# Top-2 routed spiking mixture-of-experts feed-forward layer with sparse event gathers

A Trainium2 kernel in raw Bass, and a series of changes to it. Each change is traced through the code, then its result is given.

The kernel turns `x` into spikes: for eight groups of two token tiles the vector engine makes rates and threshold floors, the tensor engine cumulates and differences them, and the scalar engine copies thresholds and spikes out of PSUM. Active tokens are packed into `SLOTS` = 256 slots, routed to two of eight experts under a capacity, and listed as pairs and events in `slot_map`. Pool gathers the rows of `w1` that the events name; the tensor engine then runs `hidden`, `project` and `combine` over four expert pairs, with weights and activations split into high and low parts. A `verdict` over `faults` decides whether a general path must run. Engines are ordered only by explicit semaphores; the vector engine counts many of its own steps in `vec`.

## The inputs

The reference program's inputs, by name, type and shape:

~~~text
x: float32 [32, 64, 256]
cond_1024: float32 [32, 256]
L0_ffn_router_w: float32 [8, 256]
L0_ffn_w1: float32 [8, 256, 1024]
L0_ffn_w2: float32 [8, 1024, 256]
~~~

## The kernel

This version passes the check below. Parts that the changes do not touch are left out, as marked.

~~~python
from contextlib import ExitStack
import concourse.bass as bass
import numpy as np
from concourse import mybir
F32 = mybir.dt.float32
F32R = mybir.dt.float32r
BF16 = mybir.dt.bfloat16
I32 = mybir.dt.int32
U32 = mybir.dt.uint32
ALU = mybir.AluOpType
ACT = mybir.ActivationFunctionType
AX_X = mybir.AxisListType.X
P = 128
DT = np.float32(0.001)
SPIKE = float(np.float32(1.0) / DT)
TOP_K = 2
CAP_FACTOR = 1.25
HALF_ULP = 2.0 ** -25
RUN_MAX = 0.49
FAR = 4096.0
def adaln_ffn_kernel(nc, x, cond, router_w, w1, w2, out):
    B, T, H = x.shape
    E, _, FFN = w1.shape
    N = B * T
    TILES = N // P
    BPT = P // T
    KC = H // P
    FC = FFN // P
    CAP = max(1, int(CAP_FACTOR * N / E * TOP_K))
    ST = 2
    SLOTS = ST * P
    PAIRS = P
    EVENTS = P
    JM = 8
    D = E // 2
    INFO = PAIRS + JM + 2
    X_MAX = RUN_MAX / (T * float(DT)) - 0.05
    PARTS = ((0, 10), (10, TILES))
    WARM_START = 8
    WARM = (3, 3, 1)
    POOL_TILES = 1
    XG = TILES // 2
    GW = 2 * H
    x_tiles = x.rearrange("(j h) t c -> (h t) j c", h=BPT)
# ... lines 45 to 47 left out
    with ExitStack() as ctx:
        def sb(name, shape, dt=F32):
            return ctx.enter_context(nc.sbuf_tensor(name, shape, dt))
        def psum(name, shape, dt=F32):
            return ctx.enter_context(nc.psum_tensor(name, shape, dt))
        def sem(name):
            return ctx.enter_context(nc.semaphore(name))
# ... lines 55 to 67 left out
        first_two = sb("first_two", [P, TOP_K * E])
        desc = sb("desc", [P, E])
        carry = sb("carry", [P, TILES])
        cond3 = sb("cond3", [3 * B, H])
        theta = sb("theta", [3 * B, H])
        theta_r = sb("theta_r", [3 * B, H])
        theta_hi = sb("theta_hi", [3 * B, H], BF16)
        theta_mid = sb("theta_mid", [3 * B, H], BF16)
        theta3 = sb("theta3", [3 * B, H], BF16)
        in_range = sb("in_range", [3 * B, H])
        spread = sb("spread", [3 * B, B, T], BF16)
        router_rows = sb("router_rows", [E, H])
        routerT = sb("routerT", [P, KC, E])
# ... lines 81 to 84 left out
        RING = 4
        rate = sb("rate", [P, RING, 2, H])
        theta_tok = sb("theta_tok", [P, TILES, H])
        XW = H + 4
# ... lines 89 to 105 left out
        best = sb("best", [P, ST, JM])
        best_at = sb("best_at", [P, ST, JM], U32)
        chosen = sb("chosen", [P, ST, TOP_K * E], BF16)
        token_no = sb("token_no", [P, ST])
        inactive = sb("inactive", [P, ST])
        unused = sb("unused", [P, ST])
        base = sb("base", [P, ST, TOP_K * E])
        rank_s = sb("rank_s", [P, ST, TOP_K * E])
        kept = sb("kept", [P, ST, TOP_K * E])
        routed = sb("routed", [P, ST, 2 * E], BF16)
        pair_at = sb("pair_at", [P, ST, E])
        places = sb("places", [P, ST, 2 * E])
        ev_start = sb("ev_start", [P, ST, E])
        top_sum = sb("top_sum", [P, ST])
# ... lines 120 to 126 left out
        PI = 4
# ... lines 128 to 140 left out
        WR = 4
# ... lines 142 to 159 left out
        NV = 1 + 1 + ST + 1 + 2 * ST * E
# ... lines 161 to 186 left out
        GQ = 4
        NQ = TILES // GQ
        V = 28
# ... lines 190 to 221 left out
        act_set = sem("act_set")
        info_set = sem("info_set")
        prefixed = sem("prefixed")
        slots_set = sem("slots_set")
        slotted = sem("slotted")
        slotted2 = sem("slotted2")
        pair_at_set = sem("pair_at_set")
        pairs_mapped = sem("pairs_mapped")
        compactT = sem("compactT")
        spikesT_out = sem("spikesT_out")
        spikesT_out2 = sem("spikesT_out2")
        informed = sem("informed")
        keyed_mm = sem("keyed_mm")
# ... lines 235 to 285 left out
        CUM = [bank[i] for i in range(3)]
        DIF = [bank[3 + i] for i in range(3)]
        TH = [bank[6 + i] for i in range(2)]
# ... lines 289 to 298 left out
        MAP = [bank[i][:, 0:INFO] for i in (0, 1, 6, 7)]
        OUT = [bank[t][:, 0:H] for t in range(ST)]
        HID = [[bank[2], bank[3]], [bank[4], bank[5]]]
        Y = [bank[6][:, 0:H], bank[7][:, 0:H]]
        CH = FC // 2
# ... lines 304 to 340 left out
        def _(pool):
# ... lines 342 to 357 left out
            g.affine_select(out=step_seq[:, :], in_=step_seq[:, :], compare_op=ALU.not_equal, fill=1.0, base=0,
                            pattern=[[-1, P]], channel_multiplier=1).then_inc(consts, 1)
            pool.wait_ge(consts, 8)
            g.memset(cum_seq[0:T, T:P], 0.0).then_inc(masks, 1)
            g.affine_select(out=step_seq[:, :], in_=step_seq[:, :], compare_op=ALU.not_equal, fill=-1.0, base=1,
                            pattern=[[-1, P]], channel_multiplier=1).then_inc(consts, 1)
            pool.wait_ge(consts, 9)
            g.memset(step_seq[0:T, T:P], 0.0).then_inc(masks, 1)
            g.affine_select(out=ident[:, :], in_=ident[:, :], compare_op=ALU.not_equal, fill=1.0, base=0,
                            pattern=[[-1, P]], channel_multiplier=1).then_inc(masks, 1)
            def numbers(out, pattern, base=0, step=0):
                return g.iota(out, pattern, base=base, channel_multiplier=step,
                              allow_small_or_imprecise_dtypes=True)
            g.memset(zeros_b[:, :], 0.0).then_inc(masks, 1)
            numbers(slot1[:, :], [[1, SLOTS]], 1).then_inc(slot1_set, 1)
            numbers(spikes[:, :, H], [[0, TILES]], step=1).then_inc(masks, 1)
            numbers(spikes[:, :, H + 1], [[1, TILES]]).then_inc(masks, 1)
            g.memset(carry[:, :], 1.0).then_inc(masks, 1)
            g.memset(x_bound[:, :], -X_MAX).then_inc(masks, 1)
            g.memset(before[:, 0:1], 0.0).then_inc(masks, 1)
            numbers(place[:, :], [[1, EVENTS]]).then_inc(masks, 1)
            numbers(eight[:, :], [[1, JM]]).then_inc(masks, 1)
            numbers(part[:, :], [[0, 1]], step=1).then_inc(masks, 1)
            numbers(slot_no[:, :], [[P, ST]], step=1).then_inc(masks, 1)
            numbers(desc[:, :], [[-1, E]], E).then_inc(masks, 1)
            g.memset(first_two[:, :], 0.0).then_inc(consts, 1)
            g.memset(faults[:, 1:2], 0.0).then_inc(masks, 1)
            for e in range(E):
                g.memset(slot_map[:, :, e, INFO - 1:INFO], float(e % 2 * H) - FAR).then_inc(masks, 1)
            pool.wait_ge(consts, 10)
            g.memset(first_two[:, 0:1], 1.0).then_inc(masks, 1)
            g.memset(first_two[:, E + 1:E + 2], 1.0).then_inc(masks, 1)
            pool.wait_ge(slot1_set, 1)
            for k in range(KC):
                g.affine_select(out=key_diag[:, k, :], in_=slot1[:, k * P:(k + 1) * P], compare_op=ALU.is_equal,
                                fill=0.0, base=0, pattern=[[-1, P]], channel_multiplier=1).then_inc(masks, 1)
            for d in range(D):
                g.memset(w1_got[:, d, :], 0.0).then_inc(cleared, 1)
            pool.wait_ge(cleared, D)
            pool.wait_ge(slots_set, 2)
            for j in range(TILES - POOL_TILES, TILES):
                g.tensor_scalar(to_slot[:, j, :], slot1[:, :], slot_of[:, j:j + 1], None, ALU.is_equal).then_inc(slotted2, 1)
            def split_w2(e):
                pool.wait_ge(w2_hi_set, e + 1)
                if e >= 2:
                    pool.wait_ge(y_ready, e - 1)
                g.tensor_tensor(w2_lo[:, e % 2, :, :], w2_sb[:, e % WR, :, :], w2_hi[:, e % 3, :, :],
                                ALU.subtract).then_inc(w2_lo_set[e], 1)
            def map_pairs(e):
                for t in range(ST):
                    ins = g.tensor_scalar(slot_map[:, t, e, 0:PAIRS], slot1[:, 0:PAIRS], pair_at[:, t, e:e + 1],
                                          None, ALU.is_equal)
                ins.then_inc(pairs_mapped, 1)
            def gather(d):
                pool.wait_ge(indexed, d + 1)
                g.indirect_dma_start(
                    out=w1_got[:, d, :], out_offset=None, in_=w1_rows[:, :],
                    in_offset=bass.IndirectOffsetOnAxis(ap=w1_index[:, d:d + 1], axis=0),
                    bounds_check=E * H - 1, oob_is_err=False, compute_op=ALU.bypass).then_inc(w1_in[d], 16)
            split_w2(0)
            pool.wait_ge(pair_at_set, 1)
            for e in range(1, 4):
                map_pairs(e)
            gather(0)
            map_pairs(4)
            map_pairs(5)
            gather(1)
            map_pairs(6)
            map_pairs(7)
            gather(2)
            gather(3)
            split_w2(3)
            split_w2(5)
            pool.wait_ge(copied, 16)
            for t in range(ST):
                pool.wait_ge(out_set, t + 1)
                g.indirect_dma_start(
                    out=out_rows[:, :], out_offset=bass.IndirectOffsetOnAxis(ap=out_index[:, t:t + 1], axis=0),
                    in_=ffn_out[:, t, :], in_offset=None, bounds_check=N - 1, oob_is_err=False,
                    compute_op=ALU.add).then_inc(added, 16)
            pool.wait_ge(added, 16 * ST)
        MASKS = 30
        @block.tensor
        def _(pe):
            def keep_warm(n):
                for _ in range(n):
                    nc.tensor.matmul(bank[2][:, 0:4 * P], ones_b[:, :],
                                     ones_b[:, :].unsqueeze(1).to_broadcast([P, 4, P]), start=True, stop=True)
            def spread_theta(g):
                if g >= 2:
                    pe.wait_ge(theta_out, g - 1)
                for i in range(2):
                    j = 2 * g + i
                    mm = nc.tensor.matmul(TH[g % 2][:, i * H:(i + 1) * H],
                                          spread[:, BPT * j:BPT * (j + 1), :].rearrange("k b t -> k (b t)"),
                                          theta3[:, :], start=True, stop=True)
                mm.then_inc(thetas, 1)
            def cumulate(g):
                pe.wait_ge(rates, g + 1)
                if g >= 3:
                    pe.wait_ge(floored, g - 2)
                nc.tensor.matmul(CUM[g % 3][:, 0:GW], cum_seq[:, :],
                                 rate[:, g % RING, :, :].rearrange("p j c -> p (j c)"),
                                 start=True, stop=True).then_inc(cums, 1)
            def difference(g):
                pe.wait_ge(floored, g + 1)
                if g == 2:
                    pe.wait_ge(router_out, 1)
                if g >= 3:
                    pe.wait_ge(counted, 2 * (g - 2))
                nc.tensor.matmul(DIF[g % 3][:, 0:GW], step_seq[:, :],
                                 floors[:, g % RING, :, :].rearrange("p j c -> p (j c)"),
                                 start=True, stop=True).then_inc(diffs, 1)
            def count_active(part):
                lo, hi = PARTS[part]
                pe.wait_ge(act_set, part + 1)
                pe.wait_ge(masks, MASKS)
                if part == 0:
                    pe.wait_ge(theta_out, XG)
                nc.tensor.matmul(within_ps[:, lo:hi], cum_tile[:, :], active[:, lo:hi], start=True, stop=True)
                nc.tensor.matmul(total_ps_s[:, lo:hi], ones_b[:, :], active[:, lo:hi], start=True, stop=True).then_inc(prefixed, 1)
            pe.wait_ge(ones_set, 1)
            keep_warm(WARM_START)
            pe.wait_ge(few_in, 16)
            pe.wait_ge(masks, 6)
            for k in range(KC):
                mm = nc.tensor.transpose(bank[5][:, k * E:(k + 1) * E], router_rows[:, k * P:(k + 1) * P], ident[0:E, 0:E])
            mm.then_inc(router_t, 1)
            keep_warm(4)
            pe.wait_ge(theta_set, 1)
            spread_theta(0)
            spread_theta(1)
            for g in range(XG):
                cumulate(g)
                if g + 2 < XG:
                    spread_theta(g + 2)
                if g:
                    difference(g - 1)
            count_active(0)
            difference(XG - 1)
            def compact_tile(j):
                if j < TILES - POOL_TILES:
                    pe.wait_ge(slotted, j + 1)
                else:
                    pe.wait_ge(slotted2, j + 1 - (TILES - POOL_TILES))
                for k in range(KC):
                    mm = nc.tensor.matmul(slotsT_ps[k], spikes[:, j, k * P:(k + 1) * P], to_slot[:, j, :],
                                          start=(j == 0), stop=(j == TILES - 1))
                return mm
# ... lines 507 to 512 left out
            pe.wait_ge(router3_set, 1)
            pe.wait_ge(info_set, len(PARTS))
            def take_info(t):
                for j in range(TILES):
                    mm = nc.tensor.matmul(info_ps[:, t, :], to_slot[:, j, t * P:(t + 1) * P], spikes[:, j, H:H + 3],
                                          start=(j == 0), stop=(j == TILES - 1))
                mm.then_inc(informed, 1)
# ... lines 520 to 533 left out
            def count_slots(dst, src):
                for t in range(ST):
                    mm = nc.tensor.matmul(dst[:, t, :], cum_tile[:, :], src[:, t, :], start=True, stop=(t == 0))
                    for before_t in range(t):
                        mm = nc.tensor.matmul(dst[:, t, :], ones_b[:, :], src[:, before_t, :],
                                              start=False, stop=(before_t == t - 1))
                return mm
            pe.wait_ge(chose, TOP_K)
            count_slots(rank_ps_s, chosen).then_inc(ranked, 1)
            nc.tensor.matmul(place_ps[:, 0, :], ones_b[:, :], zeros_b[:, :], start=True, stop=False)
            pe.wait_ge(routes, 1)
# ... lines 545 to 548 left out
                    nc.tensor.matmul(place_ps[:, t, 1::2], ones_b[:, :], routed[:, u, 0::2],
                                     start=False, stop=False, skip_group_check=True)
                mm = nc.tensor.matmul(place_ps[:, t, :], cum_tile[:, :], routed[:, t, :], start=False, stop=True)
            mm.then_inc(placed, 1)
            def make_map(d):
                n = 0
                for e in (2 * d, 2 * d + 1):
                    pe.wait_ge(maps_set, e + 1)
                    if e:
                        pe.wait_ge(pairs_mapped, e)
                    for edge in (from_start, from_end):
                        for t in range(ST):
                            mm = nc.tensor.matmul(MAP[d], edge[:, t, e, :], slot_map[:, t, e, :],
                                                  start=(n == 0), stop=(n == 4 * ST - 1))
                            n += 1
                mm.then_inc(mapped, 1)
            def take_pairs():
                pe.wait_ge(info_set2, 1)
                for e in range(E):
                    for t in range(ST):
                        mm = nc.tensor.matmul(pair_ps[:, e, :], slot_map[:, t, e, 0:PAIRS], pair_info[:, t, :, e],
                                              start=(t == 0), stop=(t == ST - 1))
                mm.then_inc(pair_mm, 1)
            def hidden(d):
                pe.wait_ge(w1_in[d], 16)
                pe.wait_ge(map_out, d + 1)
                for half in range(2):
                    if d >= 2:
                        pe.wait_ge(h_done, 4 * (d - 2) + 2 + half + 1)
                    for i in range(CH):
                        f = half * CH + i
                        mm = nc.tensor.matmul(HID[d % 2][half][:, i * PAIRS:(i + 1) * PAIRS],
                                              w1_got[:, d, f * P:(f + 1) * P], ev_pair[:, d, :], start=True, stop=True)
                    mm.then_inc(h_ready, 1)
            def project(e):
                d = e // 2
                if e >= 2:
                    pe.wait_ge(y_set, e - 1)
                    if e % 2:
                        pe.wait_ge(y_hi_set, d)
                else:
                    pe.wait_ge(map_out, 3 + e)
                pe.wait_ge(w2_hi_set, e + 1)
                for f in range(FC):
                    if f % CH == 0:
                        pe.wait_ge(h_done, 4 * d + f // CH + 1)
                    nc.tensor.matmul(Y[e % 2], hT_hi[:, d % 2, f, :], w2_hi[:, e % 3, f, :],
                                     start=(f == 0), stop=False)
                pe.wait_ge(w2_lo_set[e], 1)
                for f in range(FC):
                    nc.tensor.matmul(Y[e % 2], hT_hi[:, d % 2, f, :], w2_lo[:, e % 2, f, :],
                                     start=False, stop=False)
                for f in range(FC):
                    if f % CH == 0:
                        pe.wait_ge(h_lo_set, 2 * d + f // CH + 1)
                    mm = nc.tensor.matmul(Y[e % 2], hT_lo[:, d % 2, f, :], w2_hi[:, e % 3, f, :],
                                          start=False, stop=(f == FC - 1))
                mm.then_inc(y_ready, 1)
            def combine(d):
                pe.wait_ge(paired, d + 1)
                if d == D - 1:
                    pe.wait_ge(y_set, 2 * d + 2)
                    for t in range(ST):
                        nc.tensor.matmul(OUT[t], to_out[:, d, t * P:(t + 1) * P].bitcast(F32), y[:, d % 2, :],
                                         start=False, stop=True).then_inc(combined, 1)
                    return
                pe.wait_ge(y_hi_set, d + 1)
                for t in range(ST):
                    nc.tensor.matmul(OUT[t], to_out[:, d, t * P:(t + 1) * P], y_hi[:, d % 2, :],
                                     start=(d == 0), stop=False)
                pe.wait_ge(y_lo_set, d + 1)
                for t in range(ST):
                    nc.tensor.matmul(OUT[t], to_out[:, d, t * P:(t + 1) * P], y_lo[:, d % 2, :],
                                     start=False, stop=False).then_inc(combined, 1)
            for d in range(D - 1):
                make_map(d)
                keep_warm(WARM[d])
            hidden(0)
            project(0)
            make_map(D - 1)
            take_pairs()
            for d in range(D):
                if d + 1 < D:
                    hidden(d + 1)
                project(2 * d + 1)
                if d + 1 < D:
                    project(2 * d + 2)
                combine(d)
            pe.wait_ge(summed_up, 1)
            nc.tensor.matmul(verdict_ps, fine_sum[:, :], carry_f[:, :], start=True, stop=True).then_inc(verdict_mm, 1)
            pe.wait_ge(added, 16 * ST)
            pe.wait_ge(verdict_set, 1)
            with pe.If(pe.value_load(verdict[0:1, 0:1]) != P * NV):
                pe.sem_inc(y_mm, 1)
# ... lines 643 to 682 left out
        def _(act):
            act.dma_start(router_rows[:, :], router_w).then_inc(few_in, 16)
            def take_theta(g):
                act.wait_ge(thetas, g + 1)
                nc.scalar.copy(theta_tok[:, 2 * g:2 * g + 2, :].rearrange("p j c -> p (j c)"), TH[g % 2][:, 0:GW]).then_inc(theta_out, 1)
            def take_spikes(g):
                act.wait_ge(diffs, g + 1)
                for i in range(2):
                    j = 2 * g + i
                    nc.scalar.activation(spikes[:, j, 0:H], DIF[g % 3][:, i * H:(i + 1) * H], ACT.Copy,
                                         accum_out=count[:, j:j + 1]).then_inc(counted, 1)
# ... lines 694 to 701 left out
            def round_w2(e):
                act.wait_ge(w2_in[e], 16)
                if e >= 3:
                    act.wait_ge(y_ready, e - 2)
                nc.scalar.copy(w2_hi[:, e % 3, :, :], w2_sb[:, e % WR, :, :]).then_inc(w2_hi_set, 1)
            def take_map(d):
                act.wait_ge(info_out, d + 1)
                nc.scalar.copy(ev_pair[:, d, :], MAP[d][:, 0:PAIRS]).then_inc(map_out, 1)
            def gelu(d):
                if d >= 2:
                    act.wait_ge(y_ready, 2 * (d - 1))
                for dst in (hT_hi, hT):
                    for half in range(2):
                        act.wait_ge(h_ready, 2 * d + half + 1)
                        nc.scalar.activation(dst[:, d % 2, half * CH:(half + 1) * CH, :].rearrange("p f n -> p (f n)"),
                                             HID[d % 2][half][:, 0:CH * PAIRS], ACT.Gelu, scale=SPIKE).then_inc(h_done, 1)
            round_w2(0)
            round_w2(1)
# ... lines 720 to 726 left out
            act.wait_ge(informed, ST)
            act.wait_ge(masks, MASKS)
            nc.scalar.activation(to_slot[:, :, :].rearrange("p j s -> p (j s)"), x_sb[:, :, :].rearrange("p j c -> p (j c)"),
                                 ACT.Relu, bias=x_bound[:, 0:1], accum_out=faults[:, 0:1]).then_inc(x_seen, 1)
            for d in range(D - 1):
                take_map(d)
            gelu(0)
            round_w2(3)
            take_map(D - 1)
            gelu(1)
            round_w2(4)
            round_w2(5)
            gelu(2)
            round_w2(6)
            round_w2(7)
# ... lines 742 to 759 left out
        def _(dve):
            v = nc.vector
            steps = [0]
            def link(ins):
                steps[0] += 1
                ins.then_inc(vec, 1)
                dve.wait_ge(vec, steps[0])
            def loose(ins):
                steps[0] += 1
                ins.then_inc(vec, 1)
            v.memset(warm[:, 0:1], 0.0).then_inc(warm_set, 1)
            loose(v.memset(carry_f[:, :], 1.0))
            dve.wait_ge(masks, 3)
            loose(v.tensor_copy(spread[:, :, :], ident3[:, :].unsqueeze(2).to_broadcast([3 * B, B, T])))
            dve.wait_ge(small_in, 16)
            link(v.tensor_scalar(theta[:, :], cond3[:, :], -1.0, 1.0, ALU.mult, ALU.add))
            link(v.tensor_scalar(theta[:, :], theta[:, :], -HALF_ULP, None, ALU.add))
            link(v.tensor_copy(theta_hi[:, :], theta[:, :]))
            link(v.tensor_tensor(theta_r[:, :], theta[:, :], theta_hi[:, :], ALU.subtract))
            link(v.tensor_copy(theta_mid[:, :], theta_r[:, :]))
            loose(v.tensor_copy(theta3[0:B, :], theta_hi[0:B, :]))
            loose(v.tensor_copy(theta3[B:2 * B, :], theta_mid[B:2 * B, :]))
            v.tensor_tensor(theta3[2 * B:, :], theta_r[2 * B:, :], theta_mid[2 * B:, :], ALU.subtract).then_inc(theta_set, 1)
            def take_rates(g):
                dve.wait_ge(x_in[g], 16)
                v.tensor_scalar(rate[:, g % RING, :, :], x_sb[:, 2 * g:2 * g + 2, :], 0.0, float(DT),
                                ALU.max, ALU.mult).then_inc(rates, 1)
            def mark_active(part):
                lo, hi = PARTS[part]
                dve.wait_ge(counted, hi)
                v.tensor_scalar(active[:, lo:hi], count[:, lo:hi], 0.5, None, ALU.is_gt).then_inc(act_set, 1)
                v.tensor_copy(spikes[:, lo:hi, H + 2], count[:, lo:hi]).then_inc(info_set, 1)
            def take_slots(part, maps=()):
                lo, hi = PARTS[part]
                dve.wait_ge(act_set, part + 1)
                dve.wait_ge(masks, MASKS)
                dve.wait_ge(prefixed, part + 1)
                loose(v.tensor_tensor_scan(before[:, lo + 1:hi + 1], carry[:, lo:hi], total_ps_s[:, lo:hi],
                                           before[:, lo:lo + 1] if part else 0.0, ALU.mult, ALU.add))
                for j in maps[0:1]:
                    map_slots(j)
                dve.wait_ge(vec, steps[0])
                loose(v.tensor_tensor(rank_t[:, lo:hi], within_ps[:, lo:hi], before[:, lo:hi], ALU.add))
                for j in maps[1:2]:
                    map_slots(j)
                dve.wait_ge(vec, steps[0])
                v.tensor_tensor(slot_of[:, lo:hi], rank_t[:, lo:hi], active[:, lo:hi], ALU.mult).then_inc(slots_set, 1)
                for j in maps[2:3]:
                    map_slots(j)
                dve.wait_ge(slots_set, part + 1)
            def map_slots(j):
                v.tensor_scalar(to_slot[:, j, :], slot1[:, :], slot_of[:, j:j + 1], None, ALU.is_equal).then_inc(slotted, 1)
# ... lines 812 to 815 left out
            for g in range(XG):
# ... lines 817 to 820 left out
                v.tensor_tensor(floors[:, g % RING, :, :].rearrange("p j c -> p (j c)"), CUM[g % 3][:, 0:GW],
                                theta_tok[:, 2 * g:2 * g + 2, :].rearrange("p j c -> p (j c)"), ALU.is_ge).then_inc(floored, 1)
                if g + 2 < XG:
                    take_rates(g + 2)
                dve.wait_ge(vec, steps[0])
                if g == 0:
                    dve.wait_ge(router_out, 1)
# ... lines 828 to 830 left out
                if g == 2:
                    loose(v.tensor_tensor(router_r[:, :, :], router_s[:, :, :], router3[:, 0, :, :], ALU.subtract))
                if g == 3:
                    loose(v.tensor_copy(router3[:, 1, :, :], router_r[:, :, :]))
                if g == 4:
                    v.tensor_tensor(router3[:, 2, :, :], router_r[:, :, :], router3[:, 1, :, :], ALU.subtract).then_inc(router3_set, 1)
                if g == XG - 2:
                    mark_active(0)
            take_slots(0)
            for j in range(4):
                map_slots(j)
            mark_active(1)
            for j in range(4, 7):
                map_slots(j)
            take_slots(1, maps=(7, 8, 9))
            for j in range(10, TILES - POOL_TILES):
                map_slots(j)
            loose(v.tensor_scalar(unused[:, :], slot_no[:, :], before[:, TILES:TILES + 1], FAR, ALU.is_ge, ALU.mult))
            dve.wait_ge(compactT, 1)
            v.tensor_copy(spikesT[:, 1, :], slotsT_ps[1]).then_inc(spikesT_out2, 1)
            dve.wait_ge(logits, 1)
            link(v.tensor_reduce(top_l[:, :], logit_s, AX_X, ALU.max))
            v.tensor_tensor(shifted[:, :, :], logit_s, top_l[:, :].unsqueeze(2).to_broadcast([P, ST, E]),
                            ALU.subtract).then_inc(shift_set, 1)
            dve.wait_ge(informed, ST)
            loose(v.tensor_copy(slot_info[:, :, :], info_ps))
            dve.wait_ge(exps, 1)
            for t in range(ST):
                loose(v.max(best[:, t, :], expo[:, t, :]))
            dve.wait_ge(vec, steps[0] - ST)
            loose(v.scalar_tensor_tensor(token_no[:, :], slot_info[:, :, 1], float(P), slot_info[:, :, 0], ALU.mult, ALU.add))
            dve.wait_ge(vec, steps[0] - 1)
            for t in range(ST):
                loose(v.max_index(best_at[:, t, :], best[:, t, :], expo[:, t, :]))
            dve.wait_ge(vec, steps[0] - ST)
            loose(v.tensor_tensor(inactive[:, :], token_no[:, :], slot_no[:, :], ALU.subtract))
            dve.wait_ge(vec, steps[0] - 1)
            for k in range(TOP_K):
                v.tensor_tensor(chosen[:, :, k * E:(k + 1) * E], eight[:, :].unsqueeze(1).to_broadcast([P, ST, E]),
                                best_at[:, :, k].unsqueeze(2).to_broadcast([P, ST, E]), ALU.is_equal).then_inc(chose, 1)
            dve.wait_ge(vec, steps[0])
            for t in range(ST):
                loose(v.tensor_scalar(base[:, t, :], first_two[:, :], inactive[:, t:t + 1], unused[:, t:t + 1], ALU.mult, ALU.add))
            dve.wait_ge(chose, TOP_K)
            dve.wait_ge(ranked, 1)
            dve.wait_ge(vec, steps[0])
            link(v.tensor_tensor(rank_s[:, :, :], rank_ps_s, base[:, :, :], ALU.add))
            link(v.scalar_tensor_tensor(kept[:, :, :], rank_s[:, :, :], float(CAP), chosen[:, :, :], ALU.is_le, ALU.mult))
            link(v.tensor_tensor(routed[:, :, 0:E], kept[:, :, 0:E], kept[:, :, E:2 * E], ALU.add))
            v.tensor_tensor(routed[:, :, E:2 * E], routed[:, :, 0:E],
                            slot_info[:, :, 2].unsqueeze(2).to_broadcast([P, ST, E]), ALU.mult).then_inc(routes, 1)
            dve.wait_ge(keyed_mm, 1)
            loose(v.max(chan[:, 0, :], keyed_ps[0]))
            dve.wait_ge(routes, 1)
            dve.wait_ge(placed, 1)
            v.tensor_tensor(pair_at[:, :, :], place_ps[:, :, 0:E], routed[:, :, 0:E], ALU.mult).then_inc(pair_at_set, 1)
            loose(v.tensor_tensor(ev_start[:, :, :], place_ps[:, :, E:2 * E], routed[:, :, E:2 * E], ALU.subtract))
            loose(v.tensor_copy(places[:, :, :], place_ps))
            loose(v.max(chan[:, 1, :], keyed_ps[1]))
            dve.wait_ge(vec, steps[0])
            for t in range(ST):
                loose(v.tensor_copy(slot_map[:, t, :, PAIRS:PAIRS + JM], chan[:, t, :].unsqueeze(1).to_broadcast([P, E, JM])))
            loose(v.tensor_copy(slot_map[:, :, :, PAIRS + JM], ev_start[:, :, :]))
            def make_maps(e):
                for t in range(ST):
                    v.tensor_scalar(from_start[:, t, e, :], place[:, :], ev_start[:, t, e:e + 1], None, ALU.is_ge)
                    ins = v.tensor_scalar(from_end[:, t, e, :], place[:, :], places[:, t, E + e:E + e + 1], -1.0, ALU.is_ge, ALU.mult)
                    if e == 0:
                        ins = v.tensor_scalar(slot_map[:, t, e, 0:PAIRS], slot1[:, 0:PAIRS], pair_at[:, t, e:e + 1], None, ALU.is_equal)
                ins.then_inc(maps_set, 1)
            def make_indices(d):
                one = lambda tile: tile[:, d:d + 1]
                dve.wait_ge(mapped, d + 1)
                link(v.tensor_scalar(one(nth), MAP[d][:, PAIRS + JM:PAIRS + JM + 1], -1.0, part[:, 0:1], ALU.mult, ALU.add))
                loose(v.tensor_scalar(one(ev_base), MAP[d][:, INFO - 1:INFO], 2 * d * H - 1 + FAR, None, ALU.add))
                v.scalar_tensor_tensor(nth_chan[:, d, :], eight[:, :], one(nth), MAP[d][:, PAIRS:PAIRS + JM],
                                       ALU.is_equal, ALU.mult, accum_out=one(ev_chan)).then_inc(info_out, 1)
                dve.wait_ge(info_out, d + 1)
                dve.wait_ge(vec, steps[0])
                v.tensor_scalar(one(w1_index), one(ev_chan), one(ev_base), 0.0, ALU.add, ALU.max).then_inc(indexed, 1)
            def split_w2(e):
                dve.wait_ge(w2_hi_set, e + 1)
                if e >= 2:
                    dve.wait_ge(y_ready, e - 1)
                v.tensor_tensor(w2_lo[:, e % 2, :, :], w2_sb[:, e % WR, :, :], w2_hi[:, e % 3, :, :],
                                ALU.subtract).then_inc(w2_lo_set[e], 1)
            def split_h(d):
                for half in range(2):
                    dve.wait_ge(h_done, 4 * d + 2 + half + 1)
                    at = (slice(None), d % 2, slice(half * CH, (half + 1) * CH), slice(None))
                    v.tensor_tensor(hT_lo[at], hT[at], hT_hi[at], ALU.subtract).then_inc(h_lo_set, 1)
            def take_y(e):
                d = e // 2
                dve.wait_ge(y_ready, e + 1)
                if e % 2 == 0:
                    v.tensor_scalar(y_even[:, d % 2, :], Y[0], pair_gate[:, e:e + 1], None, ALU.mult).then_inc(y_set, 1)
                else:
                    dve.wait_ge(y_set, e)
                    v.scalar_tensor_tensor(y[:, d % 2, :], Y[1], pair_gate[:, e:e + 1], y_even[:, d % 2, :],
                                           ALU.mult, ALU.add).then_inc(y_set, 1)
            def split_y(d):
                if d >= 2:
                    dve.wait_ge(combined, ST * (d - 1))
                v.scalar_tensor_tensor(y_hi[:, d % 2, :], Y[1], pair_gate[:, 2 * d + 1:2 * d + 2], y_even[:, d % 2, :],
                                       ALU.mult, ALU.add).then_inc(y_hi_set, 1)
                dve.wait_ge(y_hi_set, d + 1)
                dve.wait_ge(y_set, 2 * d + 2)
                v.tensor_tensor(y_lo[:, d % 2, :], y[:, d % 2, :], y_hi[:, d % 2, :], ALU.subtract).then_inc(y_lo_set, 1)
# ... lines 939 to 946 left out
            make_maps(4)
            dve.wait_ge(vec, steps[0])
            loose(v.tensor_tensor(gate1[:, :], best[:, :, 0], top_inv[:, :], ALU.mult))
            loose(v.tensor_tensor(gate2[:, :], best[:, :, 1], top_inv[:, :], ALU.mult))
# ... lines 951 to 957 left out
            make_maps(7)
            dve.wait_ge(vec, steps[0])
            link(v.tensor_tensor(gates[:, :, :], gates_a[:, :, :], gates_b[:, :, :], ALU.add))
            link(v.tensor_copy(pair_info[:, :, 0, :], gates[:, :, :]))
            link(v.tensor_tensor(gates_r[:, :, :], gates[:, :, :], pair_info[:, :, 0, :], ALU.subtract))
            link(v.tensor_copy(pair_info[:, :, 1, :], gates_r[:, :, :]))
            loose(v.tensor_scalar(pair_info[:, :, 3, :], slot_no[:, :].unsqueeze(2).to_broadcast([P, ST, E]), 1.0, None, ALU.add))
            v.tensor_tensor(pair_info[:, :, 2, :], gates_r[:, :, :], pair_info[:, :, 1, :], ALU.subtract).then_inc(info_set2, 1)
            split_h(0)
            split_w2(1)
            make_indices(3)
            dve.wait_ge(pair_mm, 1)
            link(v.tensor_copy(pairs[:, :, :], pair_ps))
            loose(v.tensor_tensor(pair_slot[:, :], pairs[:, 0::2, 3], pairs[:, 1::2, 3], ALU.add))
            link(v.tensor_tensor(pair_a[:, :], pairs[:, :, 0], pairs[:, :, 1], ALU.add))
            link(v.tensor_tensor(pair_gate[:, :], pair_a[:, :], pairs[:, :, 2], ALU.add))
            take_y(0)
            def map_out_slots(d):
                v.tensor_scalar(to_out[:, d, :], slot1[:, :], pair_slot[:, d:d + 1], None, ALU.is_equal).then_inc(paired, 1)
            map_out_slots(0)
            split_w2(2)
            split_h(1)
            take_y(1)
            split_y(0)
            for d in range(1, D):
                map_out_slots(d)
            take_y(2)
            split_w2(4)
            split_h(2)
            C = 1
            link(v.tensor_scalar(in_range[:, :], cond3[:, :], 0.0, None, ALU.is_ge))
            link(v.scalar_tensor_tensor(theta_r[:, :], cond3[:, :], 1.0, in_range[:, :], ALU.is_lt, ALU.mult))
            link(v.tensor_reduce(theta[:, 0:1], theta_r[:, :], AX_X, ALU.add))
            loose(v.tensor_scalar(faults[0:3 * B, C:C + 1], theta[:, 0:1], -1.0, float(H), ALU.mult, ALU.add))
            C += 1
            loose(v.tensor_scalar(faults[:, C:C + 1], before[:, TILES:TILES + 1], -float(SLOTS), None, ALU.add))
            C += 1
            take_y(3)
            split_y(1)
            take_y(4)
            split_w2(6)
            split_h(3)
            take_y(5)
            split_y(2)
            split_w2(7)
            link(v.tensor_scalar(chan_hit[:, :, :], chan[:, :, :], 0.0, None, ALU.is_gt))
            link(v.tensor_reduce(hits[:, :], chan_hit[:, :, :], AX_X, ALU.add))
            loose(v.tensor_tensor(faults[:, C:C + ST], hits[:, :], slot_info[:, :, 2], ALU.not_equal))
            C += ST
            for ends, room in ((0, PAIRS), (E, EVENTS)):
                loose(v.tensor_scalar(faults[:, C:C + ST * E].rearrange("p (t e) -> p t e", t=ST),
                                      places[:, :, ends:ends + E], -float(room), None, ALU.add))
                C += ST * E
            assert C == NV
            dve.wait_ge(x_seen, 1)
            dve.wait_ge(vec, steps[0])
            take_y(6)
            link(v.tensor_scalar(fine[:, :], faults[:, :], 0.0, None, ALU.is_le))
            v.tensor_reduce(fine_sum[:, :], fine[:, :], AX_X, ALU.add).then_inc(summed_up, 1)
            take_y(7)
            dve.wait_ge(verdict_mm, 1)
            link(v.tensor_copy(fine_all[:, :], verdict_ps))
            v.tensor_copy(verdict[:, :], fine_all[:, :]).then_inc(verdict_set, 1)
            dve.wait_ge(added, 16 * ST)
            dve.wait_ge(verdict_set, 1)
            with dve.If(dve.value_load(verdict[0:1, 0:1]) != P * NV):
                dve.sem_inc(g_rates, 1)
# ... lines 1025 to 1027 left out
                def set_up(ins):
                    setup[0] += 1
                    ins.then_inc(turned_out, 1)
                    dve.wait_ge(turned_out, setup[0])
# ... lines 1032 to 1037 left out
                with dve.Fori(0, TILES) as j:
                    done = [0]
                    def link(ins):
                        done[0] += 1
                        ins.then_inc(g_vec, 1)
                        dve.wait_ge(g_vec, j * V + done[0])
                    one = lambda n: g_one[:, n:n + 1]
                    dve.wait_ge(gx_in, j * 16 + 16)
                    v.tensor_scalar(g_rate[:, :], g_x[:, :], 0.0, float(DT), ALU.max, ALU.mult).then_inc(g_rates, 1)
                    dve.wait_ge(g_cums, j + 1)
                    for k in range(KC):
# ... lines 1049 to 1101 left out
_INS = ["x", "cond_1024", "L0_ffn_router_w", "L0_ffn_w1", "L0_ffn_w2"]
_OUTS = [((32, 64, 256), "float32")]
def kernel(**inputs):
# ... lines 1105 to 1110 left out
    for name in _INS:
        a = _np.ascontiguousarray(inputs[name])
        arrays[f"in_{name}_dram"] = a
        args.append(nc.dram_tensor(f"in_{name}_dram", a.shape, _mybir.dt.from_np(a.dtype), kind="ExternalInput").ap())
    for i, (shape, dtype) in enumerate(_OUTS):
        dt = _mybir.dt.from_np(_np.dtype(dtype))
        args.append(nc.dram_tensor(f"out_{i}_dram", shape, dt, kind="ExternalOutput").ap())
# ... lines 1118 to 1121 left out
~~~

## The check

Each version is built for the chip and then run in the instruction-level simulator with its race detector on. The run must end, and the outputs must be finite and agree with the reference within bounds. A version can fail by a data race (a PSUM bank conflict among them), a semaphore race, a deadlock, NaN or inf, wrong values, a read of memory that it has not written, or a refusal by the build. The simulator fills memory that was never written with NaN and refuses most reads of bytes that still belong to an earlier tile.

## Change 1, to the kernel above

~~~diff
--- before.py
+++ after.py
@@ -488,12 +488,13 @@
             spread_theta(0)
             spread_theta(1)
             for g in range(XG):
+                if g == XG - 1:
+                    count_active(0)
                 cumulate(g)
                 if g + 2 < XG:
                     spread_theta(g + 2)
                 if g:
                     difference(g - 1)
-            count_active(0)
             difference(XG - 1)
             def compact_tile(j):
                 if j < TILES - POOL_TILES:
@@ -834,9 +835,10 @@
                     loose(v.tensor_copy(router3[:, 1, :, :], router_r[:, :, :]))
                 if g == 4:
                     v.tensor_tensor(router3[:, 2, :, :], router_r[:, :, :], router3[:, 1, :, :], ALU.subtract).then_inc(router3_set, 1)
+                if g == XG - 3:
+                    mark_active(0)
                 if g == XG - 2:
-                    mark_active(0)
-            take_slots(0)
+                    take_slots(0)
             for j in range(4):
                 map_slots(j)
             mark_active(1)
@@ -880,14 +882,14 @@
             v.tensor_tensor(routed[:, :, E:2 * E], routed[:, :, 0:E],
                             slot_info[:, :, 2].unsqueeze(2).to_broadcast([P, ST, E]), ALU.mult).then_inc(routes, 1)
             dve.wait_ge(keyed_mm, 1)
-            loose(v.max(chan[:, 0, :], keyed_ps[0]))
+            for t in range(ST):
+                loose(v.max(chan[:, t, :], keyed_ps[t]))
             dve.wait_ge(routes, 1)
             dve.wait_ge(placed, 1)
             v.tensor_tensor(pair_at[:, :, :], place_ps[:, :, 0:E], routed[:, :, 0:E], ALU.mult).then_inc(pair_at_set, 1)
             loose(v.tensor_tensor(ev_start[:, :, :], place_ps[:, :, E:2 * E], routed[:, :, E:2 * E], ALU.subtract))
             loose(v.tensor_copy(places[:, :, :], place_ps))
-            loose(v.max(chan[:, 1, :], keyed_ps[1]))
-            dve.wait_ge(vec, steps[0])
+            dve.wait_ge(vec, steps[0] - 2)
             for t in range(ST):
                 loose(v.tensor_copy(slot_map[:, t, :, PAIRS:PAIRS + JM], chan[:, t, :].unsqueeze(1).to_broadcast([P, E, JM])))
             loose(v.tensor_copy(slot_map[:, :, :, PAIRS + JM], ev_start[:, :, :]))
~~~

The change runs `mark_active(0)`, `take_slots(0)` and `count_active(0)` earlier in the group loops, and places both `chan` maxima together ahead of a wait on `steps[0] - 2`. Two things are to be checked: whether the tensor engine can raise `prefixed` while the vector engine waits inside its loop, and whether `ev_start` is complete before the copy into `slot_map[:, :, :, PAIRS + JM]` reads it.

`XG` is 8. At vector `g` = 5, `mark_active(0)` waits for `counted` at 10, the output of groups 0 to 4; `difference(4)` is issued in tensor iteration 5 and needs `floored` at 5. At `g` = 6, `take_slots(0)` waits for `prefixed`. The tensor engine reaches `count_active(0)` at the top of iteration 7, after `difference(5)`, which needs `floored` at 6. That count and `act_set` are both raised at vector `g` = 5, so the wait needs no later vector work.

Let `vec` stand at s before the maxima. They make s+1 and s+2, `ev_start` makes s+3 and `places` s+4; `pair_at` raises another semaphore. `dve.wait_ge(vec, steps[0] - 2)` asks for s+2, which covers the maxima but not `ev_start`. The copy into `slot_map[:, :, :, PAIRS + JM]` then reads `ev_start` with no wait for s+3, an unordered read after write on one engine. The Trainium skill's "VectorE: DVE Perf Modes" measured that one intervening vector instruction removes such a stale read; three intervene here, yet the race detector still requires a wait.

Verdict: it fails with a data race.

Result: the version failed with a data race.

~~~text
RaceCondition: Single-core race (core 0)
READ(ev_start) without proper synchronization with prior op WRITE(ev_start) which is DVE instruction #81, but this READ is only synchronized with DVE instructions through #79.
Prior Instruction I-1460 : DVE TensorTensor out=[dt.float32@ev_start_set:[[16, 128], [1, 16]]] in=[dt.float32@bank4_set+72:[[512, 128], [16, 2], [1, 8]], dt.bfloat16@routed_set+8:[[32, 128], [16, 2], [1, 8]]] op=AluOpType.subtract  update:S[vec]++1
Current Instruction I-1465 : DVE TensorCopy out=[dt.bfloat16@slot_map_set+136:[[2208, 128], [138, 16]]] in=[dt.float32@ev_start_set:[[16, 128], [1, 16]]]  update:S[vec]++1
~~~

## Change 2, to the kernel above

~~~diff
--- before.py
+++ after.py
@@ -71,7 +71,6 @@
         cond3 = sb("cond3", [3 * B, H])
         theta = sb("theta", [3 * B, H])
         theta_r = sb("theta_r", [3 * B, H])
-        theta_hi = sb("theta_hi", [3 * B, H], BF16)
         theta_mid = sb("theta_mid", [3 * B, H], BF16)
         theta3 = sb("theta3", [3 * B, H], BF16)
         in_range = sb("in_range", [3 * B, H])
@@ -423,7 +422,6 @@
             map_pairs(5)
             gather(1)
             map_pairs(6)
-            map_pairs(7)
             gather(2)
             gather(3)
             split_w2(3)
@@ -483,12 +481,13 @@
             for k in range(KC):
                 mm = nc.tensor.transpose(bank[5][:, k * E:(k + 1) * E], router_rows[:, k * P:(k + 1) * P], ident[0:E, 0:E])
             mm.then_inc(router_t, 1)
-            keep_warm(4)
+            keep_warm(3)
             pe.wait_ge(theta_set, 1)
             spread_theta(0)
-            spread_theta(1)
             for g in range(XG):
                 cumulate(g)
+                if g == 0:
+                    spread_theta(1)
                 if g + 2 < XG:
                     spread_theta(g + 2)
                 if g:
@@ -554,7 +553,7 @@
                 n = 0
                 for e in (2 * d, 2 * d + 1):
                     pe.wait_ge(maps_set, e + 1)
-                    if e:
+                    if 0 < e < E - 1:
                         pe.wait_ge(pairs_mapped, e)
                     for edge in (from_start, from_end):
                         for t in range(ST):
@@ -624,16 +623,18 @@
                 make_map(d)
                 keep_warm(WARM[d])
             hidden(0)
+            make_map(D - 1)
             project(0)
-            make_map(D - 1)
             take_pairs()
             for d in range(D):
                 if d + 1 < D:
                     hidden(d + 1)
+                if d:
+                    combine(d - 1)
                 project(2 * d + 1)
                 if d + 1 < D:
                     project(2 * d + 2)
-                combine(d)
+            combine(D - 1)
             pe.wait_ge(summed_up, 1)
             nc.tensor.matmul(verdict_ps, fine_sum[:, :], carry_f[:, :], start=True, stop=True).then_inc(verdict_mm, 1)
             pe.wait_ge(added, 16 * ST)
@@ -731,8 +732,8 @@
             for d in range(D - 1):
                 take_map(d)
             gelu(0)
+            take_map(D - 1)
             round_w2(3)
-            take_map(D - 1)
             gelu(1)
             round_w2(4)
             round_w2(5)
@@ -774,10 +775,9 @@
             dve.wait_ge(small_in, 16)
             link(v.tensor_scalar(theta[:, :], cond3[:, :], -1.0, 1.0, ALU.mult, ALU.add))
             link(v.tensor_scalar(theta[:, :], theta[:, :], -HALF_ULP, None, ALU.add))
-            link(v.tensor_copy(theta_hi[:, :], theta[:, :]))
-            link(v.tensor_tensor(theta_r[:, :], theta[:, :], theta_hi[:, :], ALU.subtract))
+            link(v.tensor_copy(theta3[:, :], theta[:, :]))
+            link(v.tensor_tensor(theta_r[:, :], theta[:, :], theta3[:, :], ALU.subtract))
             link(v.tensor_copy(theta_mid[:, :], theta_r[:, :]))
-            loose(v.tensor_copy(theta3[0:B, :], theta_hi[0:B, :]))
             loose(v.tensor_copy(theta3[B:2 * B, :], theta_mid[B:2 * B, :]))
             v.tensor_tensor(theta3[2 * B:, :], theta_r[2 * B:, :], theta_mid[2 * B:, :], ALU.subtract).then_inc(theta_set, 1)
             def take_rates(g):
@@ -880,22 +880,23 @@
             v.tensor_tensor(routed[:, :, E:2 * E], routed[:, :, 0:E],
                             slot_info[:, :, 2].unsqueeze(2).to_broadcast([P, ST, E]), ALU.mult).then_inc(routes, 1)
             dve.wait_ge(keyed_mm, 1)
-            loose(v.max(chan[:, 0, :], keyed_ps[0]))
+            for t in range(ST):
+                loose(v.max(chan[:, t, :], keyed_ps[t]))
             dve.wait_ge(routes, 1)
             dve.wait_ge(placed, 1)
             v.tensor_tensor(pair_at[:, :, :], place_ps[:, :, 0:E], routed[:, :, 0:E], ALU.mult).then_inc(pair_at_set, 1)
             loose(v.tensor_tensor(ev_start[:, :, :], place_ps[:, :, E:2 * E], routed[:, :, E:2 * E], ALU.subtract))
             loose(v.tensor_copy(places[:, :, :], place_ps))
-            loose(v.max(chan[:, 1, :], keyed_ps[1]))
-            dve.wait_ge(vec, steps[0])
+            dve.wait_ge(vec, steps[0] - 2)
             for t in range(ST):
                 loose(v.tensor_copy(slot_map[:, t, :, PAIRS:PAIRS + JM], chan[:, t, :].unsqueeze(1).to_broadcast([P, E, JM])))
+            dve.wait_ge(vec, steps[0] - ST)
             loose(v.tensor_copy(slot_map[:, :, :, PAIRS + JM], ev_start[:, :, :]))
             def make_maps(e):
                 for t in range(ST):
                     v.tensor_scalar(from_start[:, t, e, :], place[:, :], ev_start[:, t, e:e + 1], None, ALU.is_ge)
                     ins = v.tensor_scalar(from_end[:, t, e, :], place[:, :], places[:, t, E + e:E + e + 1], -1.0, ALU.is_ge, ALU.mult)
-                    if e == 0:
+                    if e in (0, E - 1):
                         ins = v.tensor_scalar(slot_map[:, t, e, 0:PAIRS], slot1[:, 0:PAIRS], pair_at[:, t, e:e + 1], None, ALU.is_equal)
                 ins.then_inc(maps_set, 1)
             def make_indices(d):
@@ -964,8 +965,8 @@
             loose(v.tensor_scalar(pair_info[:, :, 3, :], slot_no[:, :].unsqueeze(2).to_broadcast([P, ST, E]), 1.0, None, ALU.add))
             v.tensor_tensor(pair_info[:, :, 2, :], gates_r[:, :, :], pair_info[:, :, 1, :], ALU.subtract).then_inc(info_set2, 1)
             split_h(0)
+            make_indices(3)
             split_w2(1)
-            make_indices(3)
             dve.wait_ge(pair_mm, 1)
             link(v.tensor_copy(pairs[:, :, :], pair_ps))
             loose(v.tensor_tensor(pair_slot[:, :], pairs[:, 0::2, 3], pairs[:, 1::2, 3], ALU.add))
@@ -974,12 +975,11 @@
             take_y(0)
             def map_out_slots(d):
                 v.tensor_scalar(to_out[:, d, :], slot1[:, :], pair_slot[:, d:d + 1], None, ALU.is_equal).then_inc(paired, 1)
-            map_out_slots(0)
             split_w2(2)
             split_h(1)
             take_y(1)
             split_y(0)
-            for d in range(1, D):
+            for d in range(D):
                 map_out_slots(d)
             take_y(2)
             split_w2(4)
~~~

The change stages the high part in `theta3` instead of `theta_hi`, moves the last expert's pair map to `make_maps`, and reorders `spread_theta(1)`, `make_map(D - 1)`, `combine` and their neighbours. Two things are to be checked: whether `make_map(D - 1)` and `take_pairs` read a finished `slot_map` for expert `E - 1`, and whether the delayed `combine` calls satisfy every wait on `combined` and `paired`.

`make_maps(7)` writes `slot_map[:, t, 7, 0:PAIRS]` for both `t`, and the last write raises `maps_set` to 8. The Trainium skill's "PSUM — Partial Sum Buffer" calls the vector queue strict FIFO, so the `chan` and `ev_start` columns stand before that count. Pool's `map_pairs` calls for 1 to 6 give `pairs_mapped` 6. `make_map(3)` waits for 6 at expert 6 and, by `if 0 < e < E - 1:`, for `maps_set` 8 alone at expert 7. `take_pairs` follows on the same queue. `make_map(3)` writes `bank[7]`, `project(0)` writes `bank[6]`, and `make_maps(7)` needs nothing from `project(0)`.

`combine(0)` now follows `hidden(2)` and precedes `project(3)`. It needs `split_y(0)` and `paired` at 1; `split_y(0)` and all four `map_out_slots` follow `take_y(1)`, which waits for nothing that the tensor engine does after `project(1)`. `combine(1)` and `combine(2)` follow `project(3)` and `project(5)`, which feed their `split_y`. `split_y(2)` waits for `combined` at 2, both increments of `combine(0)`, so half 0 of `y_hi` and `y_lo` is free. `combine(3)` waits for `y_set` 8 and `paired` 4, the totals raised.

Verdict: it passes the check.

Result: the version passed the check.

## Change 3, to the kernel above

~~~diff
--- before.py
+++ after.py
@@ -488,12 +488,13 @@
             spread_theta(0)
             spread_theta(1)
             for g in range(XG):
+                if g == XG - 1:
+                    count_active(0)
                 cumulate(g)
                 if g + 2 < XG:
                     spread_theta(g + 2)
                 if g:
                     difference(g - 1)
-            count_active(0)
             difference(XG - 1)
             def compact_tile(j):
                 if j < TILES - POOL_TILES:
@@ -834,9 +835,10 @@
                     loose(v.tensor_copy(router3[:, 1, :, :], router_r[:, :, :]))
                 if g == 4:
                     v.tensor_tensor(router3[:, 2, :, :], router_r[:, :, :], router3[:, 1, :, :], ALU.subtract).then_inc(router3_set, 1)
+                if g == XG - 3:
+                    mark_active(0)
                 if g == XG - 2:
-                    mark_active(0)
-            take_slots(0)
+                    take_slots(0)
             for j in range(4):
                 map_slots(j)
             mark_active(1)
@@ -880,16 +882,17 @@
             v.tensor_tensor(routed[:, :, E:2 * E], routed[:, :, 0:E],
                             slot_info[:, :, 2].unsqueeze(2).to_broadcast([P, ST, E]), ALU.mult).then_inc(routes, 1)
             dve.wait_ge(keyed_mm, 1)
-            loose(v.max(chan[:, 0, :], keyed_ps[0]))
+            for t in range(ST):
+                loose(v.max(chan[:, t, :], keyed_ps[t]))
             dve.wait_ge(routes, 1)
             dve.wait_ge(placed, 1)
             v.tensor_tensor(pair_at[:, :, :], place_ps[:, :, 0:E], routed[:, :, 0:E], ALU.mult).then_inc(pair_at_set, 1)
             loose(v.tensor_tensor(ev_start[:, :, :], place_ps[:, :, E:2 * E], routed[:, :, E:2 * E], ALU.subtract))
             loose(v.tensor_copy(places[:, :, :], place_ps))
-            loose(v.max(chan[:, 1, :], keyed_ps[1]))
-            dve.wait_ge(vec, steps[0])
+            dve.wait_ge(vec, steps[0] - 2)
             for t in range(ST):
                 loose(v.tensor_copy(slot_map[:, t, :, PAIRS:PAIRS + JM], chan[:, t, :].unsqueeze(1).to_broadcast([P, E, JM])))
+            dve.wait_ge(vec, steps[0] - ST)
             loose(v.tensor_copy(slot_map[:, :, :, PAIRS + JM], ev_start[:, :, :]))
             def make_maps(e):
                 for t in range(ST):
~~~

The change runs `mark_active(0)`, `take_slots(0)` and `count_active(0)` earlier in the group loops, and groups the `chan` maxima with separate waits before the two kinds of `slot_map` copy. Two things are to be checked: whether `vec` at `steps[0] - 2` and `steps[0] - ST` covers `chan`, `ev_start` and `places`, and whether `count_active(0)` can finish without vector work queued behind `take_slots(0)`.

Let `vec` stand at s before the maxima. The two `chan` maxima bring it to s+1 and s+2, `ev_start` to s+3 and `places` to s+4. `dve.wait_ge(vec, steps[0] - 2)` asks for s+2, so both `chan` rows are complete before the two copies that read them. Those copies raise `steps[0]` to s+6, and `dve.wait_ge(vec, steps[0] - ST)` asks for s+4. `ev_start` and `places` are therefore complete before the copy into `slot_map[:, :, :, PAIRS + JM]` and before `make_maps` reads either.

`XG` is 8. `take_slots(0)` waits for `prefixed` at vector `g` = 6. The tensor engine's `count_active(0)` opens iteration 7, behind `difference(5)`, which needs `floored` at 6, and `cumulate(6)`, which needs `rates` at 7. Those come from vector iterations 5 and 4. `act_set` is raised by `mark_active(0)` at `g` = 5, whose `counted` of 10 ends with `difference(4)`, issued in tensor iteration 5. `theta_out` at 8 rests on `spread_theta(7)`, also issued there. No term names the vector work of `g` = 7, which is all that the wait holds back in the loop.

Verdict: it passes the check.

Result: the version passed the check.

## Change 4, on top of change 2

~~~diff
--- before.py
+++ after.py
@@ -108,8 +108,9 @@
         token_no = sb("token_no", [P, ST])
         inactive = sb("inactive", [P, ST])
         unused = sb("unused", [P, ST])
-        base = sb("base", [P, ST, TOP_K * E])
-        rank_s = sb("rank_s", [P, ST, TOP_K * E])
+        free_room = sb("free_room", [P, ST])
+        room_left = sb("room_left", [P, ST, TOP_K * E])
+        limit = sb("limit", [P, ST, TOP_K * E])
         kept = sb("kept", [P, ST, TOP_K * E])
         routed = sb("routed", [P, ST, 2 * E], BF16)
         pair_at = sb("pair_at", [P, ST, E])
@@ -224,6 +225,8 @@
         slots_set = sem("slots_set")
         slotted = sem("slotted")
         slotted2 = sem("slotted2")
+        chan_set = sem("chan_set")
+        chan_mapped = sem("chan_mapped")
         pair_at_set = sem("pair_at_set")
         pairs_mapped = sem("pairs_mapped")
         compactT = sem("compactT")
@@ -384,8 +387,8 @@
             for e in range(E):
                 g.memset(slot_map[:, :, e, INFO - 1:INFO], float(e % 2 * H) - FAR).then_inc(masks, 1)
             pool.wait_ge(consts, 10)
-            g.memset(first_two[:, 0:1], 1.0).then_inc(masks, 1)
-            g.memset(first_two[:, E + 1:E + 2], 1.0).then_inc(masks, 1)
+            g.memset(first_two[:, 0:1], -1.0).then_inc(masks, 1)
+            g.memset(first_two[:, E + 1:E + 2], -1.0).then_inc(masks, 1)
             pool.wait_ge(slot1_set, 1)
             for k in range(KC):
                 g.affine_select(out=key_diag[:, k, :], in_=slot1[:, k * P:(k + 1) * P], compare_op=ALU.is_equal,
@@ -414,6 +417,10 @@
                     in_offset=bass.IndirectOffsetOnAxis(ap=w1_index[:, d:d + 1], axis=0),
                     bounds_check=E * H - 1, oob_is_err=False, compute_op=ALU.bypass).then_inc(w1_in[d], 16)
             split_w2(0)
+            for t in range(ST):
+                pool.wait_ge(chan_set, t + 1)
+                g.tensor_copy(slot_map[:, t, :, PAIRS:PAIRS + JM],
+                              chan[:, t, :].unsqueeze(1).to_broadcast([P, E, JM])).then_inc(chan_mapped, 1)
             pool.wait_ge(pair_at_set, 1)
             for e in range(1, 4):
                 map_pairs(e)
@@ -551,6 +558,7 @@
             mm.then_inc(placed, 1)
             def make_map(d):
                 n = 0
+                pe.wait_ge(chan_mapped, ST)
                 for e in (2 * d, 2 * d + 1):
                     pe.wait_ge(maps_set, e + 1)
                     if 0 < e < E - 1:
@@ -845,7 +853,8 @@
             take_slots(1, maps=(7, 8, 9))
             for j in range(10, TILES - POOL_TILES):
                 map_slots(j)
-            loose(v.tensor_scalar(unused[:, :], slot_no[:, :], before[:, TILES:TILES + 1], FAR, ALU.is_ge, ALU.mult))
+            link(v.tensor_scalar(unused[:, :], slot_no[:, :], before[:, TILES:TILES + 1], FAR, ALU.is_ge, ALU.mult))
+            loose(v.tensor_scalar(free_room[:, :], unused[:, :], -1.0, float(CAP + 1), ALU.mult, ALU.add))
             dve.wait_ge(compactT, 1)
             v.tensor_copy(spikesT[:, 1, :], slotsT_ps[1]).then_inc(spikesT_out2, 1)
             dve.wait_ge(logits, 1)
@@ -870,28 +879,27 @@
                                 best_at[:, :, k].unsqueeze(2).to_broadcast([P, ST, E]), ALU.is_equal).then_inc(chose, 1)
             dve.wait_ge(vec, steps[0])
             for t in range(ST):
-                loose(v.tensor_scalar(base[:, t, :], first_two[:, :], inactive[:, t:t + 1], unused[:, t:t + 1], ALU.mult, ALU.add))
+                loose(v.tensor_scalar(room_left[:, t, :], first_two[:, :], inactive[:, t:t + 1], free_room[:, t:t + 1], ALU.mult, ALU.add))
+            dve.wait_ge(chose, TOP_K)
+            dve.wait_ge(vec, steps[0])
+            link(v.tensor_tensor(limit[:, :, :], room_left[:, :, :], chosen[:, :, :], ALU.mult))
             dve.wait_ge(chose, TOP_K)
             dve.wait_ge(ranked, 1)
             dve.wait_ge(vec, steps[0])
-            link(v.tensor_tensor(rank_s[:, :, :], rank_ps_s, base[:, :, :], ALU.add))
-            link(v.scalar_tensor_tensor(kept[:, :, :], rank_s[:, :, :], float(CAP), chosen[:, :, :], ALU.is_le, ALU.mult))
+            link(v.tensor_tensor(kept[:, :, :], rank_ps_s, limit[:, :, :], ALU.is_lt))
             link(v.tensor_tensor(routed[:, :, 0:E], kept[:, :, 0:E], kept[:, :, E:2 * E], ALU.add))
             v.tensor_tensor(routed[:, :, E:2 * E], routed[:, :, 0:E],
                             slot_info[:, :, 2].unsqueeze(2).to_broadcast([P, ST, E]), ALU.mult).then_inc(routes, 1)
             dve.wait_ge(keyed_mm, 1)
             for t in range(ST):
-                loose(v.max(chan[:, t, :], keyed_ps[t]))
+                v.max(chan[:, t, :], keyed_ps[t]).then_inc(chan_set, 1)
             dve.wait_ge(routes, 1)
             dve.wait_ge(placed, 1)
             v.tensor_tensor(pair_at[:, :, :], place_ps[:, :, 0:E], routed[:, :, 0:E], ALU.mult).then_inc(pair_at_set, 1)
             loose(v.tensor_tensor(ev_start[:, :, :], place_ps[:, :, E:2 * E], routed[:, :, E:2 * E], ALU.subtract))
             loose(v.tensor_copy(places[:, :, :], place_ps))
-            dve.wait_ge(vec, steps[0] - 2)
-            for t in range(ST):
-                loose(v.tensor_copy(slot_map[:, t, :, PAIRS:PAIRS + JM], chan[:, t, :].unsqueeze(1).to_broadcast([P, E, JM])))
-            dve.wait_ge(vec, steps[0] - ST)
-            loose(v.tensor_copy(slot_map[:, :, :, PAIRS + JM], ev_start[:, :, :]))
+            loose(v.tensor_tensor(slot_map[:, :, :, PAIRS + JM], place_ps[:, :, E:2 * E], routed[:, :, E:2 * E], ALU.subtract))
+            dve.wait_ge(vec, steps[0] - 1)
             def make_maps(e):
                 for t in range(ST):
                     v.tensor_scalar(from_start[:, t, e, :], place[:, :], ev_start[:, t, e:e + 1], None, ALU.is_ge)
@@ -1000,6 +1008,7 @@
             take_y(5)
             split_y(2)
             split_w2(7)
+            dve.wait_ge(chan_set, ST)
             link(v.tensor_scalar(chan_hit[:, :, :], chan[:, :, :], 0.0, None, ALU.is_gt))
             link(v.tensor_reduce(hits[:, :], chan_hit[:, :, :], AX_X, ALU.add))
             loose(v.tensor_tensor(faults[:, C:C + ST], hits[:, :], slot_info[:, :, 2], ALU.not_equal))
~~~

The change replaces `base` and `rank_s` with a precomputed `limit` compared with `rank_ps_s`, moves the `chan` copies into `slot_map` to the Pool engine, and computes column `PAIRS + JM` directly. Two things are to be checked: whether `kept` equals the former capacity test for chosen, unchosen and unused slots, and whether `chan_mapped` and `maps_set` cover every `slot_map` column that `make_map` reads.

`CAP` is 640. `first_two` now holds -1 in its two set columns, and `free_room` is 641 minus `unused`, so `room_left` equals 641 minus the former `base`, and `limit` is that times `chosen`. Where `chosen` is 1, `rank_ps_s` below 641 - `base` means, for whole numbers, `rank_ps_s` + `base` at most 640, the former test; an unused slot carries `FAR` inside `base` on both sides. Where `chosen` is 0, `limit` is 0 and a count is never below it, so `kept` is 0, like the former product.

`slot_map` has `INFO` = 138 columns. Columns 0 to 127 come from `make_maps` for experts 0 and 7 and from `map_pairs` for 1 to 6, under `maps_set` and `pairs_mapped`. Columns 128 to 135 come from Pool after `chan_set`, and `pe.wait_ge(chan_mapped, ST)` asks for both copies. Column 136 is written on the vector queue ahead of every `make_maps`, so `maps_set` covers it. Column 137 is a Pool memset counted in `masks`, awaited in `count_active`. The wait on `steps[0] - 1` covers `ev_start` and `places`.

Verdict: it passes the check.

Result: the version passed the check.
